# A change to a kernel

A Trainium2 kernel in raw Bass. Each change is traced through the code before it is run; then its result is given, and at the end why.

## The inputs

The reference program's inputs, by name, type and shape:

~~~text
x: float32 [32, 256, 512]
adj: float32 [256, 256]
L0_gnn_wq: float32 [256]
L0_gnn_wk: float32 [256]
L0_gnn_bm: float32 [256]
L1_gnn_W_lang: float32 [512, 512]
L1_gnn_W_grav: float32 [512, 512]
L1_gnn_W_V: float32 [512, 512]
L1_gnn_W_O: float32 [512, 512]
L1_gnn_gate_logit: float32 []
L1_gnn_log_sigma: float32 []
L2_gnn_bias: float32 [512]
L3_gnn_W_lang: float32 [512, 512]
L3_gnn_W_grav: float32 [512, 512]
L3_gnn_W_V: float32 [512, 512]
L3_gnn_W_O: float32 [512, 512]
L3_gnn_gate_logit: float32 []
L3_gnn_log_sigma: float32 []
~~~

## The kernel

This version passes the check below. Parts that the changes do not touch are left out, as marked.

~~~python
from contextlib import ExitStack
import concourse.bass as bass
from concourse import mybir
from concourse.alu_op_type import AluOpType as ALU
F32 = mybir.dt.float32
F32R = mybir.dt.float32r
ACT = mybir.ActivationFunctionType
AX = mybir.AxisListType
P = 128
TILE_ORDER = (2, 1, 0, 3)
U = 512
EPS_LN = 1e-5
EPS_KERNEL = 1e-8
SLOPE = 0.01
DVE_LINKS = 18
def gnn_stack(nc, x, adj, wq, wk, bm, w1l, w1g, w1v, w1o, gate1, sigma1, bias2,
              w3l, w3g, w3v, w3o, gate3, sigma3, out):
    batches, nodes, feats = x.shape
    NT = nodes // P
    FT = feats // P
# ... lines 21 to 24 left out
    with ctx:
        def sbuf(name, shape, dtype=F32):
            return ctx.enter_context(nc.sbuf_tensor(name, shape, dtype))
        def sem(name):
            return ctx.enter_context(nc.semaphore(name))
        def sems(name):
            return [sem(f"{name}{s}") for s in range(2)]
        ident = sbuf("ident", [P, P])
# ... lines 33 to 46 left out
        w_hi = [{k: sbuf(f"w{l}{k}_hi", [P, FT, U], F32R) for k in names} for l in range(2)]
        w_lo = [{k: sbuf(f"w{l}{k}_lo", [P, FT, U], F32R) for k in names} for l in range(2)]
        full = [sbuf(f"full{s}", [P, 8, U]) for s in range(2)]
        X = [f[:, 0:2, :] for f in full]
        CUR = [f[:, 2:4, :] for f in full]
        M = [f[:, 4:8, :] for f in full]
        XS = [sbuf(f"xs{s}", [P, 4, U], F32R) for s in range(2)]
        ZS = [sbuf(f"zs{s}", [P, 8, U], F32R) for s in range(2)]
        VS = [sbuf(f"vs{s}", [P, 4, U], F32R) for s in range(2)]
# ... lines 56 to 75 left out
        psum = [ctx.enter_context(nc.psum_tensor(f"psum{s}", [P, 4, U], F32)) for s in range(2)]
# ... lines 77 to 80 left out
        HTH = [cut(t, 0, 2, nodes) for t in XS]
        HTL = [cut(t, 2, 4, nodes) for t in XS]
        YTH = [cut(t, 2, 4, nodes) for t in ZS]
# ... lines 84 to 86 left out
        ATT = [[f[:, u, :] for u in (6, 7, 7, 5)] for f in full]
        ATH = [[t[:, u, :] for u in range(4)] for t in VS]
        ATL = [[t[:, u, :] for u in (0, 1, 6, 7)] for t in ZS]
        ZH = [[cut(t, 4 * k, 4 * k + 2, nodes) for k in range(2)] for t in ZS]
        ZL = [[cut(t, 4 * k + 2, 4 * k + 4, nodes) for k in range(2)] for t in ZS]
        KTH = [cut(t, 0, 1, nodes) for t in ZS]
        KTL = [cut(t, 1, 2, nodes) for t in ZS]
        def plain(ap):
            return ap.bitcast(F32)
        def halves(row):
            return row.rearrange("p (t m) -> p t m", m=nodes)
# ... lines 98 to 130 left out
        hth_ready = sems("hth_ready")
        htl_ready = sems("htl_ready")
        z_done = sems("z_done")
# ... lines 134 to 139 stand in the diff
        sq_ready = sems("sq_ready")
        rn_ready = sems("rn_ready")
        mat_ready = sems("mat_ready")
# ... lines 143 to 158 left out
        adj_loaded = sem("adj_loaded")
        small_loaded = sem("small_loaded")
        w_loaded = [sem(f"w_loaded{n}") for n in range(8)]
        zeros_ready = sem("zeros_ready")
        ident_ready = sem("ident_ready")
        prep_link = sem("prep_link")
# ... lines 165 to 188 stand in the diff
        w2_full = full[0][:, 5, :].rearrange("p (t m) -> p t m", m=nodes)
        block = ctx.enter_context(nc.Block())
        @block.sync
        def _(sp):
            sp.dma_start(adj_nat, adj.rearrange("(t p) m -> p t m", p=P)).then_inc(adj_loaded, 16)
            for c in range(NT):
                sp.dma_start(adj_rhs[:, c, nodes:nodes + 1],
                             wq[c * P:(c + 1) * P].unsqueeze(1)).then_inc(adj_loaded, 16)
                sp.dma_start(adj_rhs[:, c, nodes + 1:nodes + 2],
                             wk[c * P:(c + 1) * P].unsqueeze(1)).then_inc(adj_loaded, 16)
            for n in range(2):
                src, dst, _, _ = loads[n]
                sp.dma_start(dst, src.rearrange("(t p) d -> p t d", p=P)).then_inc(w_loaded[n], 16)
                if n == 0:
                    sp.dma_start(X[0], x_tiles[:, 0:NT, :]).then_inc(x_loaded[0], 16)
            for c in range(NT):
                sp.dma_start(bm_col[:, c:c + 1],
                             bm[c * P:(c + 1) * P].unsqueeze(1)).then_inc(small_loaded, 16)
            sp.dma_start(bias2_row[:], bias2.unsqueeze(0).to_broadcast([P, U])).then_inc(small_loaded, 16)
            for l, (g, sg) in enumerate(((gate1, sigma1), (gate3, sigma3))):
                sp.dma_start(gate_in[:, l, 0:1], g.unsqueeze(0).to_broadcast([P, 1])).then_inc(small_loaded, 16)
                sp.dma_start(gate_in[:, l, 1:2], sg.unsqueeze(0).to_broadcast([P, 1])).then_inc(small_loaded, 16)
            for n in range(2, 8):
                src, dst, read, reads = loads[n]
                sp.wait_ge(read, reads)
                sp.dma_start(dst, src.rearrange("(t p) d -> p t d", p=P)).then_inc(w_loaded[n], 16)
            def load(s, j):
                sp.dma_start(X[s], x_tiles[:, bass.ds((j * 2 + s) * NT, NT), :]).then_inc(x_loaded[s], 16)
# ... lines 217 to 223 stand in the diff
                    sp.wait_ge(res_ready[s], i * 8 + 2)
                    load(s, i + 1)
                store(0, i)
# ... lines 227 to 229 left out
            for s in range(2):
                sp.wait_ge(stored[s], 16 * TURNS)
        @block.tensor
        def _(pe):
            mm = nc.tensor.matmul
            def product(dst, terms, late=1, wait=None):
                early = [(a[0], a[2]) for a in terms] + [(a[1], a[2]) if late else (a[0], a[3]) for a in terms]
                last = [(a[0], a[3]) if late else (a[1], a[2]) for a in terms]
                for n, (a, b) in enumerate(early):
                    mm(dst, a, b, start=(n == 0), stop=False)
                if wait:
                    pe.wait_ge(*wait)
                for n, (a, b) in enumerate(last):
                    ins = mm(dst, a, b, start=False, stop=(n == len(last) - 1))
                return ins
            def flip(dst, src):
                return mm(dst, src, ident[:], is_transpose=True, start=True, stop=True)
            pe.wait_ge(ident_ready, 1)
            pe.wait_ge(adj_loaded, 16 * 5)
            for c in range(NT):
                for o in range(NT):
                    last = flip(psum[1][:, 3, c * nodes + o * P:c * nodes + (o + 1) * P],
                                adj_nat[:, o, c * P:(c + 1) * P])
# ... lines 253 to 277 stand in the diff
                for t in TILE_ORDER:
                    cols = slice(t * P, (t + 1) * P)
                    product(psum[s][:, t, 0:nodes + 2],
                            [(XH[s][:, c, cols], XL[s][:, c, cols], adj_rhs_hi[:, c, :], adj_rhs_lo[:, c, :])
                             for c in range(NT)],
                            late=0, wait=(xl_ready[s], j + 1) if t == TILE_ORDER[0] else None).then_inc(yt_done[s], 1)
            def k_rows(s, j):
                pe.wait_ge(kmat_ready[s], j + 1)
                for t in range(FT):
                    flip(psum[s][:, 2, t * P:(t + 1) * P], squares(M[s][:, 2, :])[:, t, :])
                flip(psum[s][:, 1, 0:P], M[s][:, 3, 0:P]).then_inc(kb_done[s], 1)
            def aggregate(s, j, tiles, jp=None):
                if jp is not None:
                    pe.wait_ge(res_ready[s], jp * 8 + 7)
                for t in tiles:
                    pe.wait_ge(ath_ready[s], j * 4 + (t + 1))
                    for o, bank in enumerate((3, 0)):
                        for y in (YTH, YTL):
                            mm(psum[s][:, bank, :], y[s][:, t, o * P:(o + 1) * P], ATH[s][t],
                               start=(t == 0 and y is YTH), stop=False)
                    pe.wait_ge(atl_ready[s], j * 4 + (t + 1))
                    for o, bank in enumerate((3, 0)):
                        last = mm(psum[s][:, bank, :], YTH[s][:, t, o * P:(o + 1) * P], ATL[s][t],
                                  start=False, stop=(t == FT - 1))
                        if t == FT - 1:
                            last.then_inc(agg_done[s], 1)
            def softmax_sums(s, j):
                pe.wait_ge(att_sum[s], j * 3 + 3)
                for t in range(FT):
                    last = mm(psum[s][:, 2, t:t + 1], ATT[s][0][:, t * P:(t + 1) * P], ones[:],
                              start=True, stop=True)
                last.then_inc(s_done[s], 1)
            def sum_rows(s, j):
                pe.wait_ge(smat_ready[s], j + 1)
                for t in range(FT):
                    last = flip(psum[s][:, 1, t * P:(t + 1) * P], squares(M[s][:, 3, :])[:, t, :])
                last.then_inc(rb_done[s], 1)
            def transpose_x(s, j, l):
                for h in range(2):
                    for n in range(NT):
                        if h == 0:
                            pe.wait_ge(cur_ready[s], j * 8 + (4 * l + n + 1))
                        for d in range(2):
                            c = (2 * h + d) * P
# ... lines 322 to 367 stand in the diff
                for t in range(4):
                    last = flip(psum[s][:, 0, t * P:(t + 1) * P], squares(M[s][:, 2, :])[:, t, :])
                last.then_inc(bc_done[s], 1)
            def transpose_k(s, j, l, lo_next=None):
# ... lines 372 to 374 left out
                for m in range(NT):
                    for n in range(NT):
                        last = flip(psum[s][:, 3, m * nodes + n * P:m * nodes + (n + 1) * P],
                                    halves(M[s][:, 0, :])[:, n, m * P:(m + 1) * P])
                last.then_inc(kt_done[s], 1)
            def mix_values(s, j, l, lo_next=None):
                pe.wait_ge(kth_ready[s], j * 2 + (l + 1))
                pe.wait_ge(vl_ready[s], j * 4 + (2 * l + 2))
                for n in range(NT):
                    if n == 1 and lo_next is not None:
                        pe.wait_ge(dq_ready[s], lo_next + 1)
                    cols = slice(n * P, (n + 1) * P)
                    product(psum[s][:, n, :],
                            [(KTH[s][:, m, cols], KTL[s][:, m, cols], VH[s][:, m, :], VL[s][:, m, :])
                             for m in range(NT)],
                            late=0, wait=(ktl_ready[s], j * 2 + (l + 1)) if n == 0 else None).then_inc(kv_done[s], 1)
            def layer2(s, j):
                pe.wait_ge(x2h_ready[s], j * 2 + 2)
                for m in range(NT):
                    cols = slice(m * P, (m + 1) * P)
                    product(psum[s][:, 2 + m, :],
                            [(w2_hi[:, n, cols], w2_lo[:, n, cols], XH[s][:, n, :], XL[s][:, n, :])
                             for n in range(NT)],
                            wait=(x2l_ready[s], j * 2 + 2) if m == 0 else None).then_inc(l2_done[s], 1)
            def start():
# ... lines 400 to 467 stand in the diff
                norm_rows(r, j, 1)
                transpose_k(r, j, 1)
# ... lines 470 to 481 left out
            tail(1, e)
        @block.scalar
# ... lines 484 to 497 stand in the diff
                    run(gate_tmp[:, l, 0:1], gate_in[:, l, 0:1], ACT.Exp, scale=-1.0).then_inc(gate_exp, 1)
                    run(inv_s2[l][:], gate_in[:, l, 1:2], ACT.Exp, scale=-2.0).then_inc(gate_exp, 1)
            def split_x(s, j):
                act.wait_ge(x_loaded[s], j * 16 + 16)
                act.wait_ge(v_done[s], j * 4)
                run(XH[s], X[s]).then_inc(xh_ready[s], 1)
            def split_adj_x(s, j):
                for n, t in enumerate(TILE_ORDER):
                    act.wait_ge(yt_done[s], j * 4 + (n + 1))
                    run(YTH[s][:, t, :], psum[s][:, t, 0:nodes]).then_inc(yth_ready[s], 1)
            def softmax_columns(s, j):
                act.wait_ge(dq_ready[s], j + 1)
                run(a_col[s][:], dq[s][:], ACT.Exp)
                run(b_col[s][:], dq[s][:], ACT.Exp, scale=SLOPE).then_inc(cols_exp[s], 1)
            def softmax_row(s, j, row):
                act.wait_ge(rows_ready[s], j * 2 + (row + 1))
                run(M[s][:, 1 - row, :], M[s][:, 1 - row, :], ACT.Exp,
                    scale=(SLOPE - 1.0, 1.0 - SLOPE)[row]).then_inc(rows_exp[s], 1)
# ... lines 516 to 523 left out
            def split_att(s, j, t):
# ... lines 525 to 527 left out
                run(ATH[s][t], ATT[s][t]).then_inc(ath_ready[s], 1)
            def sum_row(s, j):
                act.wait_ge(rb_done[s], j + 1)
                run(M[s][:, 0, :], psum[s][:, 1, :]).then_inc(rrow_ready[s], 1)
            def relu_rows(s, j):
                for o in range(NT):
                    act.wait_ge(scaled_ready[s], j * 2 + (o + 1))
                    run(M[s][:, 1 + o, :], M[s][:, 1 + o, :], ACT.Relu,
                        bias=bm_col[:, o:o + 1]).then_inc(relu_ready[s], 1)
            def split_xt(s, j, l):
                for h in range(2):
                    act.wait_ge(ht_done[s], j * 4 + (2 * l + h + 1))
                    run(XH[s][:, h, :], psum[s][:, 1 + h, :]).then_inc(hth_ready[s], 1)
            def split_z(s, j, l, kind, part):
# ... lines 542 to 547 stand in the diff
            def sq_row(s, j, l):
                act.wait_ge(bc_done[s], j * 2 + (l + 1))
                run(M[s][:, 3, 0:nodes], psum[s][:, 0, nodes:2 * nodes]).then_inc(sqrow_ready[s], 1)
            def gauss(s, j, l):
                m = halves(M[s][:, 1, :])
                for n in range(NT):
                    act.wait_ge(dist_ready[s], j * 4 + (2 * l + n + 1))
                    run(m[:, n, :], m[:, n, :], ACT.Exp, scale=inv_s2[l][:],
                        bias=gbias[s][:, n:n + 1]).then_inc(gauss_ready[s], 1)
            def split_kt(s, j, l):
                act.wait_ge(kt_done[s], j * 2 + (l + 1))
                run(ZS[s][:, 0, :], psum[s][:, 3, :]).then_inc(kth_ready[s], 1)
            def split_x2(s, j):
                for n in range(NT):
                    act.wait_ge(cur_ready[s], j * 8 + (2 + n + 1))
                    run(XH[s][:, n, :], CUR[s][:, n, :]).then_inc(x2h_ready[s], 1)
            def attention_start(s, j):
                softmax_row(s, j, 0)
                low_slope(s, j, 0)
                softmax_row(s, j, 1)
                low_slope(s, j, 1)
                split_att(s, j, 0)
                split_att(s, j, 1)
            def attention_end(s, j):
                for t in (2, 3):
                    low_slope(s, j, t)
# ... lines 574 to 597 stand in the diff
                sq_row(r, jr, 0)
# ... lines 599 to 608 stand in the diff
            def seam_slot(s, js, l, r, jr, jn):
                if jr is not None:
# ... lines 611 to 614 left out
                    gauss(r, jr, 1)
                split_z(s, js, l, 0, 0)
# ... lines 617 to 632 stand in the diff
                split_v(s, js, l, 0)
                split_v(s, js, l, 1)
# ... lines 635 to 653 left out
        def _(dve):
            tt = nc.vector.tensor_tensor
            ts = nc.vector.tensor_scalar
            stt = nc.vector.scalar_tensor_tensor
# ... lines 658 to 662 left out
            def low(dst, src, hi):
                return tt(dst, src, plain(hi), ALU.subtract)
# ... lines 665 to 677 left out
            low(adj_rhs_lo[:], adj_rhs, adj_rhs_hi[:]).then_inc(adj_prep, 1)
            def prepare_adj():
                nc.vector.tensor_copy(adj_off[:], adj_nat)
                link(tt(w2_full, adj_nat, adj_nat, ALU.mult))
                for t in range(NT):
                    blk = slice(t * P, (t + 1) * P)
                    tt(w2_full[:, t, blk], w2_full[:, t, blk], ident[:], ALU.add)
                    link(tt(scratch[t], adj_nat[:, t, blk], ident[:], ALU.mult))
                    link(tt(adj_off[:, t, blk], adj_nat[:, t, blk], scratch[t], ALU.subtract))
                link(nc.vector.tensor_copy(w2_hi[:], w2_full))
                low(w2_lo[:], w2_full, w2_hi[:])
            def prepare_gates():
                dve.wait_ge(gate_exp, 4)
                for l in range(2):
                    link(ts(gate_tmp[:, l, 1:2], gate_tmp[:, l, 0:1], 1.0, None, ALU.add))
# ... lines 693 to 706 stand in the diff
                    ins = nc.vector.bn_stats(stats[s][:, n, :], CUR[s][:, n, :])
                ins.then_inc(stats_ready[s], 1)
                dve.wait_ge(stats_ready[s], j * 4 + (layer + 1))
                nc.vector.tensor_copy(count[s][:], stats[s][:, 0, 0:1])
                for n in range(NT):
                    ins = nc.vector.bn_aggr(mv[s][:, n, :], stats[s][:, n, :])
                ins.then_inc(mean_ready[s], 1)
                dve.wait_ge(mean_ready[s], j * 4 + (layer + 1))
                ts(veps[s][:], mv[s][:, :, 1], EPS_LN, None, ALU.add).then_inc(var_ready[s], 1)
            def normalise(s, j, layer):
                dve.wait_ge(rstd_ready[s], j * 4 + (layer + 1))
                for n in range(NT):
                    ins = ts(CUR[s][:, n, :], CUR[s][:, n, :], mv[s][:, n, 0:1], rstd[s][:, n:n + 1],
                             ALU.subtract, ALU.mult)
                    ins.then_inc(cur_ready[s], 1)
            def split_adj_x(s, j):
                def lo(n):
# ... lines 724 to 753 left out
            def sum_squares(s, j):
                dve.wait_ge(s_done[s], j + 1)
                own(s, j, nc.vector.reciprocal(rsum[s][:], psum[s][:, 2, 0:FT]))
                nc.vector.tensor_copy(squares(M[s][:, 3, :]),
                                      rsum[s][:].unsqueeze(2).to_broadcast([P, FT, P])).then_inc(smat_ready[s], 1)
            def scale_agg(s, j):
                dve.wait_ge(rrow_ready[s], j + 1)
                for o, bank in enumerate((3, 0)):
                    dve.wait_ge(agg_done[s], j * 2 + (o + 1))
                    tt(M[s][:, 1 + o, :], psum[s][:, bank, :], M[s][:, 0, :],
                       ALU.mult).then_inc(scaled_ready[s], 1)
            def add_x(s, j):
                dve.wait_ge(stored[s], j * 16)
                for o in range(NT):
                    dve.wait_ge(relu_ready[s], j * 2 + (o + 1))
                    ins = tt(CUR[s][:, o, :], M[s][:, 1 + o, :], X[s][:, o, :], ALU.add)
                    ins.then_inc(res_ready[s], 1)
            def split_xt(s, j, l):
                for h in range(2):
                    dve.wait_ge(hth_ready[s], j * 4 + (2 * l + h + 1))
                    low(XL[s][:, h, :], psum[s][:, 1 + h, :], XH[s][:, h, :]).then_inc(htl_ready[s], 1)
            def split_z(s, j, l, kind, part):
                dve.wait_ge(zh_ready[s], j * 8 + (4 * l + 2 * kind + part + 1))
                low(ZS[s][:, 4 * kind + 2 + part, :], psum[s][:, (3, 0, 1, 2)[2 * kind + part], :],
                    ZS[s][:, 4 * kind + part, :]).then_inc(zl_ready[s], 1)
            def split_v(s, j, l, n):
# ... lines 780 to 786 stand in the diff
                        1.0, 0.0, ALU.mult, ALU.add, diag[s][:, 0, n:n + 1])
                own(s, j, ins)
                ts(sq_l[s][:], diag[s][:, 0, :], EPS_KERNEL ** 2, None, ALU.max)
            def cosine_start(s):
# ... lines 791 to 797 stand in the diff
                        1.0, 0.0, ALU.mult, ALU.add, diag[s][:, 1, n:n + 1])
                own(s, j, ins)
                own(s, j, ts(rnq[s][:, 1, :], diag[s][:, 1, :], -0.5, None, ALU.mult))
                ts(gbias[s][:], rnq[s][:, 1, :], inv_s2[l][:], None, ALU.mult).then_inc(sq_ready[s], 1)
            def norm_squares(s, j, l):
                dve.wait_ge(rn_ready[s], j * 2 + (l + 1))
                nc.vector.tensor_copy(
                    squares(M[s][:, 2, :]),
                    rnq[s][:].rearrange("p a b -> p (a b)").unsqueeze(2).to_broadcast([P, 4, P])
                ).then_inc(mat_ready[s], 1)
            def kernel_rows(s, j, l):
                dve.wait_ge(sqrow_ready[s], j * 2 + (l + 1))
                for n in range(NT):
                    tt(halves(M[s][:, 1, :])[:, n, :], halves(psum[s][:, 1, :])[:, n, :],
                       M[s][:, 3, 0:nodes], ALU.add).then_inc(dist_ready[s], 1)
                m = halves(M[s][:, 0, :])
                dve.wait_ge(masked_ready[s], j * 2 + (l + 1))
                for n in range(NT):
                    ins = stt(m[:, n, :], psum[s][:, 0, 0:nodes], rnq[s][:, 0, n:n + 1], m[:, n, :],
                              ALU.mult, ALU.mult, accum_out=deg[s][:, 0, n:n + 1])
                ins.then_inc(cos_ready[s], 1)
            def kernel_mix(s, j, l):
                dve.wait_ge(cos_ready[s], j * 2 + (l + 1))
                m, g = halves(M[s][:, 0, :]), halves(M[s][:, 1, :])
                for n in range(NT):
                    dve.wait_ge(gauss_ready[s], j * 4 + (2 * l + n + 1))
                    ins = stt(g[:, n, :], g[:, n, :], 1.0, adj_off[:, n, :], ALU.min, ALU.mult,
# ... lines 825 to 831 left out
                for n in range(NT):
                    ins = stt(m[:, n, :], m[:, n, :], coef[s][:, n:n + 1], g[:, n, :], ALU.mult, ALU.add)
                ins.then_inc(k_ready[s], 1)
            def split_kt(s, j, l):
                dve.wait_ge(kth_ready[s], j * 2 + (l + 1))
                low(ZS[s][:, 1, :], psum[s][:, 3, :], ZS[s][:, 0, :]).then_inc(ktl_ready[s], 1)
            def add_kv(s, j, l, n):
                dve.wait_ge(kv_done[s], j * 4 + (2 * l + n + 1))
                stt(CUR[s][:, n, :], psum[s][:, n, :], rdeg[s][:, 1, n:n + 1], CUR[s][:, n, :],
                    ALU.mult, ALU.add).then_inc(res_ready[s], 1)
            def split_x2(s, j):
                for n in range(NT):
                    dve.wait_ge(x2h_ready[s], j * 2 + (n + 1))
                    low(XL[s][:, n, :], CUR[s][:, n, :], XH[s][:, n, :]).then_inc(x2l_ready[s], 1)
            def add_bias2(s, j):
                for m in range(NT):
# ... lines 848 to 877 stand in the diff
                kernel_rows(r, jr, 0)
                kernel_mix(r, jr, 0)
                split_v(r, jr, 0, 1)
                split_z(s, js, l, 0, 0)
                split_z(s, js, l, 0, 1)
                split_kt(r, jr, 0)
                add_kv(r, jr, 0, 0)
                add_kv(r, jr, 0, 1)
                norm_stats(r, jr, 1)
                split_z(s, js, l, 1, 0)
                normalise(r, jr, 1)
                split_x2(r, jr)
                split_z(s, js, l, 1, 1)
                squares_l(s, js, l)
                add_bias2(r, jr)
                norm_stats(r, jr, 2)
                normalise(r, jr, 2)
                gauss_start(s, js, l)
# ... lines 896 to 901 left out
            def seam_slot(s, js, l, r, jr, jn):
# ... lines 903 to 905 left out
                split_z(s, js, l, 0, 0)
# ... lines 907 to 909 left out
                split_z(s, js, l, 0, 1)
                if jn is not None:
                    softmax_args(r, jn)
                if jr is not None:
# ... lines 914 to 919 stand in the diff
                    attention(r, jn, 0)
                    attention(r, jn, 1)
                if jr is not None:
                    add_kv(r, jr, 1, 1)
# ... lines 924 to 930 stand in the diff
                    attention(r, jn, 2)
                    attention(r, jn, 3)
                    split_att(r, jn, 2)
                    split_att(r, jn, 3)
                if jr is not None:
                    normalise(r, jr, 3)
                split_z(s, js, l, 1, 1)
                if jn is not None:
                    sum_squares(r, jn)
                    scale_agg(r, jn)
                squares_l(s, js, l)
                if jn is not None:
# ... lines 943 to 978 left out
        def _(pool):
# ... lines 980 to 1053 left out
~~~

## The check

Each version is built for the chip and then run in the instruction-level simulator with its race detector on. The run must end, and the outputs must be finite and agree with the reference within bounds. A version can fail by a data race, a semaphore race, a deadlock, NaN or inf, wrong values, a read of memory that it has not written, or a refusal by the build. The simulator fills memory that was never written with NaN and refuses most reads of bytes that still belong to an earlier tile.

## Change 1, to the kernel above

~~~diff
--- before.py
+++ after.py
@@ -134,6 +134,8 @@
         zh_ready = sems("zh_ready")
         zl_ready = sems("zl_ready")
         gram_done = sems("gram_done")
+        gram_copied = sems("gram_copied")
+        sym_done = sems("sym_done")
         v_done = sems("v_done")
         vh_ready = sems("vh_ready")
         vl_ready = sems("vl_ready")
@@ -165,24 +167,34 @@
         prep_pe = sem("prep_pe")
         prep_hi = sem("prep_hi")
         prep_out = sem("prep_out")
-        wv_rounded = sem("wv_rounded")
-        wv_split = sem("wv_split")
+        w_rounded = sem("w_rounded")
+        w_split = sem("w_split")
+        mirror_pe = sem("mirror_pe")
+        mirror_out = sem("mirror_out")
         gate_exp = sem("gate_exp")
         adj_t_done = sem("adj_t_done")
         adj_prep = sem("adj_prep")
-        jobs = [("l", 0), ("o", 0), ("vo", 0), ("g", 0), ("l", 1), ("o", 1), ("vo", 1), ("g", 1)]
+        jobs = [("l", 0), ("g", 0), ("o", 0), ("vo", 0), ("l", 1), ("g", 1), ("o", 1), ("vo", 1)]
         nat_a, nat_b = full[1][:, 0:4, :], full[1][:, 4:8, :]
-        nat = {"l": nat_a, "o": nat_a, "g": nat_b}
-        loads = [(w1l, nat_a, None, 0), (w1v, nat_b, None, 0), (w1o, nat_a, prep_pe, 4), (w1g, nat_b, wv_split, 2),
-                 (w3l, nat_a, prep_pe, 8), (w3v, nat_b, prep_pe, 16), (w3o, nat_a, prep_pe, 20),
-                 (w3g, nat_b, wv_split, 4)]
-        load_of_job = {0: 0, 1: 2, 3: 3, 4: 4, 5: 6, 7: 7}
-        load_of_wv = (1, 5)
-        wv_hi, wv_lo = XS[1], VS[1]
+        nat_o = nat_a
+        loads = [(w1l, nat_a, None, 0), (w1g, nat_b, None, 0), (w1o, nat_a, w_split, 2), (w1v, nat_b, w_split, 4),
+                 (w3l, nat_a, prep_pe, 12), (w3g, nat_b, w_split, 6), (w3o, nat_a, w_split, 8),
+                 (w3v, nat_b, w_split, 10)]
+        load_of_job = {2: 2, 6: 6}
+        parts = [("l", 0), ("g", 1), ("v", 3), ("l", 4), ("g", 5), ("v", 7)]
+        part_nat = {"l": nat_a, "g": nat_b, "v": nat_b}
+        part_hi = {"l": ZS[1][:, 0:4, :], "g": XS[1], "v": XS[1]}
+        part_lo = {"l": ZS[1][:, 4:8, :], "g": VS[1], "v": VS[1]}
+        part_free = (0, 0, 8, 16, 16, 24)
+        split_of_job = {0: 2, 1: 4, 3: 6, 4: 8, 5: 10, 7: 12}
         hi_of = {(k, l): w_hi[l][k] for l in range(2) for k in names}
         lo_of = {(k, l): w_lo[l][k] for l in range(2) for k in names}
         for l in range(2):
             hi_of["o", l], lo_of["o", l] = ZS[1][:, 0:4, :], ZS[1][:, 4:8, :]
+        DIAG_SLOT = ((3, 1), (1, 0), (2, 0), (3, 0))
+        def diag_hi(t, d):
+            a, b = DIAG_SLOT[d]
+            return t[:, a, b * P:(b + 1) * P]
         adj_nat = full[0][:, 2, :].rearrange("p (t m) -> p t m", m=nodes)
         adj_rhs = full[0][:, 3:5, 0:nodes + 2]
         scratch = [full[0][:, 3 + t, U - P:U] for t in range(NT)]
@@ -217,7 +229,7 @@
             def store(s, j):
                 sp.wait_ge(cur_ready[s], j * 8 + 8)
                 sp.dma_start(out_tiles[:, bass.ds((j * 2 + s) * NT, NT), :], CUR[s]).then_inc(stored[s], 16)
-            sp.wait_ge(prep_pe, 24)
+            sp.wait_ge(prep_pe, 28)
             load(1, 0)
             with sp.Fori(0, TURNS - 1) as i:
                 for s in range(2):
@@ -253,25 +265,40 @@
             last.then_inc(adj_t_done, 1)
             def prepare(q):
                 kind, l = jobs[q]
-                if kind == "vo":
-                    pe.wait_ge(prep_out, 4 * q)
-                    pe.wait_ge(wv_split, 2 * l + 2)
+                if kind == "o":
+                    pe.wait_ge(w_loaded[load_of_job[q]], 16)
                 else:
-                    pe.wait_ge(w_loaded[load_of_job[q]], 16)
+                    if kind == "vo":
+                        pe.wait_ge(prep_out, 4 * q)
+                    pe.wait_ge(w_split, split_of_job[q])
                 for t in range(FT):
                     dst = psum[1][:, t, :]
                     if q:
                         pe.wait_ge(prep_out, 4 * (q - 1) + t + 1)
+                        if t:
+                            pe.wait_ge(mirror_out, 3 * (q // 4 * 2 + min(q % 4, 2) - 1) + t)
                     elif t == 3:
                         pe.wait_ge(adj_prep, 1)
                     cols = slice(t * P, (t + 1) * P)
                     if kind == "vo":
-                        last = product(dst, [(wv_hi[:, e, cols], wv_lo[:, e, cols],
-                                              hi_of["o", l][:, e, :], lo_of["o", l][:, e, :]) for e in range(FT)])
+                        a, c = (part_hi["v"], part_lo["v"]), (hi_of["o", l], lo_of["o", l])
+                        last = product(dst, [(a[0][:, e, cols], a[1][:, e, cols], c[0][:, e, :], c[1][:, e, :])
+                                             for e in range(FT)])
+                    elif kind == "o":
+                        for e in range(FT):
+                            last = flip(dst[:, e * P:(e + 1) * P], nat_o[:, e, cols])
                     else:
-                        for e in range(FT):
-                            last = flip(dst[:, e * P:(e + 1) * P], nat[kind][:, e, cols])
+                        hi, lo, rest = part_hi[kind], part_lo[kind], slice(t * P, U)
+                        last = product(dst[:, rest], [(hi[:, e, cols], lo[:, e, cols], hi[:, e, rest], lo[:, e, rest])
+                                                      for e in range(FT)])
                     last.then_inc(prep_pe, 1)
+            def mirror(q):
+                kind, l = jobs[q]
+                for t in range(1, FT):
+                    pe.wait_ge(prep_hi, 4 * q + t)
+                    for e in range(t):
+                        last = flip(psum[1][:, t, e * P:(e + 1) * P], plain(hi_of[kind, l][:, e, t * P:(t + 1) * P]))
+                    last.then_inc(mirror_pe, 1)
             def adj_x(s, j):
                 pe.wait_ge(xh_ready[s], j + 1)
                 pe.wait_ge(cos_ready[s], j * 2)
@@ -322,46 +349,60 @@
                             last = flip(psum[s][:, 1 + h, d * nodes + n * P:d * nodes + (n + 1) * P],
                                         CUR[s][:, n, c:c + P])
                     last.then_inc(ht_done[s], 1)
-            def project(s, j, l, kind, e):
-                bank = (3, 0, 1, 2)[2 * kind + e // 2]
-                dst = psum[s][:, bank, (e % 2) * nodes:(e % 2 + 1) * nodes]
+            def project_bank(s, kind, e):
+                return psum[s][:, (3, 0, 1, 2)[2 * kind + e // 2], (e % 2) * nodes:(e % 2 + 1) * nodes]
+            def project_hi(s, j, l, kind, es):
                 wh, wl = w_hi[l]["lg"[kind]], w_lo[l]["lg"[kind]]
-                cols = slice(e * P, (e + 1) * P)
-                first = kind == 0 and e == 0
-                for h in range(2):
-                    if first:
-                        pe.wait_ge(hth_ready[s], j * 4 + (2 * l + h + 1))
-                    for d in (2 * h, 2 * h + 1):
-                        mm(dst, wh[:, d, cols], HTH[s][:, d, :], start=(d == 0), stop=False)
-                        mm(dst, wl[:, d, cols], HTH[s][:, d, :], start=False, stop=False)
-                for h in range(2):
-                    if first:
-                        pe.wait_ge(htl_ready[s], j * 4 + (2 * l + h + 1))
-                    for d in (2 * h, 2 * h + 1):
-                        last = mm(dst, wh[:, d, cols], HTL[s][:, d, :], start=False, stop=(d == FT - 1))
-                if e % 2:
-                    last.then_inc(z_done[s], 1)
-            def gram(s, j, l, kind, n):
-                if n == 0:
-                    pe.wait_ge(zl_ready[s], j * 8 + (4 * l + 2 * kind + 1))
-                    pe.wait_ge(zh_ready[s], j * 8 + (4 * l + 2 * kind + 2))
-                zh, zl = ZH[s][kind], ZL[s][kind]
-                cols = slice(n * P, (n + 1) * P)
-                hi = [(zh[:, e, cols], zh[:, e, :]) for e in range(FT)]
-                lo = [p for e in range(FT) for p in ((zh[:, e, cols], zl[:, e, :]), (zl[:, e, cols], zh[:, e, :]))]
-                for i, (a, b) in enumerate(hi + lo):
-                    if n == 0 and i == len(hi):
-                        pe.wait_ge(zl_ready[s], j * 8 + (4 * l + 2 * kind + 2))
-                    last = mm(psum[s][:, (3, 1)[kind], n * nodes:(n + 1) * nodes], a, b,
-                              start=(i == 0), stop=(i == 3 * FT - 1))
-                if n == NT - 1:
-                    last.then_inc(gram_done[s], 1)
-            def values(s, j, l, n):
+                for e in es:
+                    cols = slice(e * P, (e + 1) * P)
+                    for d in range(e + 1):
+                        if kind == 0 and d == e and e % 2 == 0:
+                            pe.wait_ge(hth_ready[s], j * 4 + (2 * l + e // 2 + 1))
+                        top = diag_hi(wl, d) if d == e else wh[:, d, cols]
+                        mm(project_bank(s, kind, e), top, HTH[s][:, d, :], start=(d == 0 and e % 2 == 0), stop=False)
+                        mm(project_bank(s, kind, e), wl[:, d, cols], HTH[s][:, d, :], start=False, stop=False)
+            def project_lo(s, j, l, kind, es):
+                wh = w_hi[l]["lg"[kind]]
+                for e in es:
+                    cols = slice(e * P, (e + 1) * P)
+                    for d in range(FT):
+                        if kind == 0 and e == 0 and d % 2 == 0:
+                            pe.wait_ge(htl_ready[s], j * 4 + (2 * l + d // 2 + 1))
+                        last = mm(project_bank(s, kind, e), wh[:, d, cols], HTL[s][:, d, :], start=False,
+                                  stop=(e % 2 == 1 and d == FT - 1))
+                last.then_inc(z_done[s], 1)
+            def gram(s, j, l, kind):
+                pe.wait_ge(zl_ready[s], j * 8 + (4 * l + 2 * kind + 1))
+                pe.wait_ge(zh_ready[s], j * 8 + (4 * l + 2 * kind + 2))
+                bank = psum[s][:, (3, 1)[kind], :]
+                for y in (ZH[s][kind], ZL[s][kind]):
+                    for e in range(FT):
+                        if y is ZL[s][kind] and e == 2:
+                            pe.wait_ge(zl_ready[s], j * 8 + (4 * l + 2 * kind + 2))
+                        for n in range(NT):
+                            last = mm(halves(bank)[:, n, :], y[:, e, n * P:(n + 1) * P], HTH[s][:, e, :],
+                                      start=(y is ZH[s][kind] and e == 0 and n == 0), stop=False)
+                last.then_inc(gram_done[s], 1)
+            def symmetrise(s, j, l, kind):
+                pe.wait_ge(gram_copied[s], j * 4 + (2 * l + kind + 1))
+                bank, half = halves(psum[s][:, (3, 1)[kind], :]), halves(M[s][:, (1, 3)[kind], :])
+                for n in range(NT):
+                    for m in range(NT):
+                        last = mm(bank[:, n, m * P:(m + 1) * P], half[:, m, n * P:(n + 1) * P], ident[:],
+                                  is_transpose=True, start=False, stop=(n == NT - 1 and m == NT - 1))
+                last.then_inc(sym_done[s], 1)
+            def values_terms(s, l, n):
                 cols = slice(n * P, (n + 1) * P)
                 wh, wl = w_hi[l]["vo"], w_lo[l]["vo"]
-                product(psum[s][:, 2 * n, :],
-                        [(HTH[s][:, d, cols], HTL[s][:, d, cols], wh[:, d, :], wl[:, d, :])
-                         for d in range(FT)]).then_inc(v_done[s], 1)
+                return [(HTH[s][:, d, cols], HTL[s][:, d, cols], wh[:, d, :], wl[:, d, :]) for d in range(FT)]
+            def values_head(s, l, n):
+                for i, (xh, xl, wh, wl) in enumerate(values_terms(s, l, n)):
+                    mm(psum[s][:, 2 * n, :], xh, wh, start=(i == 0), stop=False)
+                    mm(psum[s][:, 2 * n, :], xh, wl, start=False, stop=False)
+            def values_tail(s, l, n):
+                for i, (xh, xl, wh, wl) in enumerate(values_terms(s, l, n)):
+                    last = mm(psum[s][:, 2 * n, :], xl, wh, start=False, stop=(i == FT - 1))
+                last.then_inc(v_done[s], 1)
             def norm_rows(s, j, l):
                 pe.wait_ge(mat_ready[s], j * 2 + (l + 1))
                 pe.wait_ge(vl_ready[s], j * 4 + (2 * l + 1))
@@ -400,68 +441,78 @@
                 prepare(0)
                 pe.wait_ge(adj_prep, 1)
                 adj_x(0, 0)
+                mirror(0)
                 prepare(1)
                 k_rows(0, 0)
+                mirror(1)
                 prepare(2)
                 prepare(3)
+                aggregate(0, 0, (0, 1, 2, 3))
                 prepare(4)
-                aggregate(0, 0, (0, 1, 2, 3))
+                softmax_sums(0, 0)
+                mirror(4)
                 prepare(5)
-                softmax_sums(0, 0)
                 sum_rows(0, 0)
+                mirror(5)
                 prepare(6)
                 prepare(7)
                 transpose_x(0, 0, 0)
             def middle_slot(s, js, l, r, jr):
                 norm_rows(r, jr, 0)
-                for e in range(FT):
-                    project(s, js, l, 0, e)
+                project_hi(s, js, l, 0, (0, 1, 2, 3))
+                project_lo(s, js, l, 0, (0, 1))
+                project_lo(s, js, l, 0, (2, 3))
+                project_hi(s, js, l, 1, (0, 1))
+                project_lo(s, js, l, 1, (0, 1))
                 transpose_k(r, jr, 0)
-                project(s, js, l, 1, 0)
+                project_hi(s, js, l, 1, (2, 3))
+                project_lo(s, js, l, 1, (2, 3))
                 mix_values(r, jr, 0)
-                for e in range(1, FT):
-                    project(s, js, l, 1, e)
-                gram(s, js, l, 0, 0)
-                gram(s, js, l, 0, 1)
+                gram(s, js, l, 0)
+                gram(s, js, l, 1)
+                symmetrise(s, js, l, 0)
+                values_head(s, l, 0)
                 layer2(r, jr)
-                gram(s, js, l, 1, 0)
-                gram(s, js, l, 1, 1)
-                values(s, js, l, 0)
+                symmetrise(s, js, l, 1)
+                values_tail(s, l, 0)
+                values_head(s, l, 1)
                 transpose_x(r, jr, 1)
-                values(s, js, l, 1)
+                values_tail(s, l, 1)
             def seam_slot(s, js, l, r, jr, jn):
                 if jr is not None:
                     norm_rows(r, jr, 1)
-                for e in range(3):
-                    project(s, js, l, 0, e)
+                project_hi(s, js, l, 0, (0, 1, 2, 3))
+                project_lo(s, js, l, 0, (0, 1))
                 if jr is None:
                     pe.wait_ge(prep_out, 4 * len(jobs))
                 if jn is not None:
                     adj_x(r, jn)
-                project(s, js, l, 0, 3)
-                project(s, js, l, 1, 0)
+                project_lo(s, js, l, 0, (2, 3))
+                project_hi(s, js, l, 1, (0, 1))
+                project_lo(s, js, l, 1, (0, 1))
                 if jn is not None:
                     k_rows(r, jn)
                 if jr is not None:
                     transpose_k(r, jr, 1, jn)
-                project(s, js, l, 1, 1)
+                project_hi(s, js, l, 1, (2, 3))
+                project_lo(s, js, l, 1, (2, 3))
                 if jr is not None:
                     mix_values(r, jr, 1, jn)
-                project(s, js, l, 1, 2)
-                project(s, js, l, 1, 3)
                 if jn is not None:
                     aggregate(r, jn, (0, 1), jr)
-                gram(s, js, l, 0, 0)
+                gram(s, js, l, 0)
                 if jn is not None:
                     aggregate(r, jn, (2, 3))
                     softmax_sums(r, jn)
-                gram(s, js, l, 0, 1)
+                gram(s, js, l, 1)
+                symmetrise(s, js, l, 0)
+                values_head(s, l, 0)
                 if jn is not None:
                     sum_rows(r, jn)
-                gram(s, js, l, 1, 0)
-                gram(s, js, l, 1, 1)
-                values(s, js, l, 0)
-                values(s, js, l, 1)
+                symmetrise(s, js, l, 1)
+                values_tail(s, l, 0)
+                values_head(s, l, 1)
+                values_tail(s, l, 1)
                 if jn is not None:
                     transpose_x(r, jn, 0)
             def tail(r, j):
@@ -484,14 +535,27 @@
         def _(act):
             def run(dst, src, func=ACT.Copy, **kw):
                 return nc.scalar.activation(dst, src, func, **kw)
+            def split_weight(i):
+                kind, n = parts[i]
+                act.wait_ge(w_loaded[n], 16)
+                if part_free[i]:
+                    act.wait_ge(prep_pe, part_free[i])
+                for h in range(2):
+                    part = slice(2 * h, 2 * h + 2)
+                    run(part_hi[kind][:, part, :], part_nat[kind][:, part, :]).then_inc(w_rounded, 1)
             def prepare(q, tiles=range(FT)):
+                hi, lo = hi_of[jobs[q]], lo_of[jobs[q]]
                 for t in tiles:
                     act.wait_ge(prep_pe, 4 * q + t + 1)
-                    run(hi_of[jobs[q]][:, t, :], psum[1][:, t, :]).then_inc(prep_hi, 1)
-            def round_wv(l):
-                act.wait_ge(w_loaded[load_of_wv[l]], 16)
-                for h in range(2):
-                    run(wv_hi[:, 2 * h:2 * h + 2, :], nat_b[:, 2 * h:2 * h + 2, :]).then_inc(wv_rounded, 1)
+                    if jobs[q][0] in "lg":
+                        run(diag_hi(lo, t), psum[1][:, t, t * P:(t + 1) * P], scale=0.5)
+                        run(hi[:, t, t * P:U], psum[1][:, t, t * P:U]).then_inc(prep_hi, 1)
+                    else:
+                        run(hi[:, t, :], psum[1][:, t, :]).then_inc(prep_hi, 1)
+            def mirror(q):
+                for t in range(1, FT):
+                    act.wait_ge(mirror_pe, 3 * (q // 4 * 2 + q % 4) + t)
+                    run(hi_of[jobs[q]][:, t, 0:t * P], psum[1][:, t, 0:t * P]).then_inc(mirror_out, 1)
             def gates():
                 act.wait_ge(small_loaded, 16 * 7)
                 for l in range(2):
@@ -542,6 +606,9 @@
                 act.wait_ge(z_done[s], j * 8 + (4 * l + 2 * kind + part + 1))
                 run(ZS[s][:, 4 * kind + part, :],
                     psum[s][:, (3, 0, 1, 2)[2 * kind + part], :]).then_inc(zh_ready[s], 1)
+            def copy_gram(s, j, l, kind):
+                act.wait_ge(gram_done[s], j * 4 + (2 * l + kind + 1))
+                run(M[s][:, (1, 3)[kind], :], psum[s][:, (3, 1)[kind], :]).then_inc(gram_copied[s], 1)
             def split_v(s, j, l, n):
                 act.wait_ge(v_done[s], j * 4 + (2 * l + n + 1))
                 run(VH[s][:, n, :], psum[s][:, 2 * n, :]).then_inc(vh_ready[s], 1)
@@ -574,24 +641,31 @@
                 for t in (2, 3):
                     split_att(s, j, t)
             def start():
+                split_weight(0)
                 split_x(0, 0)
                 prepare(0)
-                round_wv(0)
+                split_weight(1)
                 split_adj_x(0, 0)
+                mirror(0)
                 prepare(1)
+                softmax_columns(0, 0)
+                split_weight(2)
+                mirror(1)
+                prepare(2)
+                attention_start(0, 0)
+                attention_end(0, 0)
+                prepare(3)
+                split_weight(3)
                 gates()
-                softmax_columns(0, 0)
-                attention_start(0, 0)
-                prepare(2, (0, 1))
-                attention_end(0, 0)
-                prepare(2, (2, 3))
-                prepare(3)
                 prepare(4)
-                round_wv(1)
+                split_weight(4)
+                mirror(4)
                 prepare(5)
                 sum_row(0, 0)
+                mirror(5)
+                split_weight(5)
+                prepare(6)
                 relu_rows(0, 0)
-                prepare(6)
                 prepare(7)
                 split_xt(0, 0, 0)
             def middle_slot(s, js, l, r, jr):
@@ -599,10 +673,12 @@
                 gauss(r, jr, 0)
                 split_z(s, js, l, 0, 0)
                 split_z(s, js, l, 0, 1)
+                split_z(s, js, l, 1, 0)
                 split_kt(r, jr, 0)
-                split_z(s, js, l, 1, 0)
+                split_z(s, js, l, 1, 1)
+                copy_gram(s, js, l, 0)
+                copy_gram(s, js, l, 1)
                 split_x2(r, jr)
-                split_z(s, js, l, 1, 1)
                 split_v(s, js, l, 0)
                 split_xt(r, jr, 1)
                 split_v(s, js, l, 1)
@@ -617,16 +693,18 @@
                 if jn is not None:
                     split_adj_x(r, jn)
                 split_z(s, js, l, 0, 1)
+                split_z(s, js, l, 1, 0)
                 if jn is not None:
                     softmax_columns(r, jn)
                 if jr is not None:
                     split_kt(r, jr, 1)
                 if jn is not None:
                     attention_start(r, jn)
-                split_z(s, js, l, 1, 0)
+                split_z(s, js, l, 1, 1)
+                copy_gram(s, js, l, 0)
                 if jn is not None:
                     attention_end(r, jn)
-                split_z(s, js, l, 1, 1)
+                copy_gram(s, js, l, 1)
                 if jn is not None:
                     sum_row(r, jn)
                     relu_rows(r, jn)
@@ -693,14 +771,25 @@
                     link(nc.vector.reciprocal(mix[l][:, 0:1], gate_tmp[:, l, 1:2]))
                     link(ts(mix[l][:, 1:2], mix[l][:, 0:1], -1.0, 1.0, ALU.mult, ALU.add))
             def prepare(q, tiles=range(FT)):
+                hi, lo = hi_of[jobs[q]], lo_of[jobs[q]]
                 for t in tiles:
                     dve.wait_ge(prep_hi, 4 * q + t + 1)
-                    low(lo_of[jobs[q]][:, t, :], psum[1][:, t, :], hi_of[jobs[q]][:, t, :]).then_inc(prep_out, 1)
-            def split_wv(l):
+                    if jobs[q][0] in "lg":
+                        own_cols, rest = slice(t * P, (t + 1) * P), slice((t + 1) * P, U)
+                        ins = stt(lo[:, t, own_cols], psum[1][:, t, own_cols], 0.5, plain(diag_hi(lo, t)),
+                                  ALU.mult, ALU.subtract)
+                        if t < FT - 1:
+                            ins = low(lo[:, t, rest], psum[1][:, t, rest], hi[:, t, rest])
+                    else:
+                        ins = low(lo[:, t, :], psum[1][:, t, :], hi[:, t, :])
+                    ins.then_inc(prep_out, 1)
+            def split_weight(i):
+                kind, _ = parts[i]
                 for h in range(2):
-                    dve.wait_ge(wv_rounded, 2 * l + h + 1)
+                    dve.wait_ge(w_rounded, 2 * i + h + 1)
                     part = slice(2 * h, 2 * h + 2)
-                    low(wv_lo[:, part, :], nat_b[:, part, :], wv_hi[:, part, :]).then_inc(wv_split, 1)
+                    low(part_lo[kind][:, part, :], part_nat[kind][:, part, :],
+                        part_hi[kind][:, part, :]).then_inc(w_split, 1)
             def norm_stats(s, j, layer):
                 for n in range(NT):
                     dve.wait_ge(res_ready[s], j * 8 + (2 * layer + n + 1))
@@ -780,7 +869,7 @@
                 dve.wait_ge(vh_ready[s], j * 4 + (2 * l + n + 1))
                 low(VL[s][:, n, :], psum[s][:, 2 * n, :], VH[s][:, n, :]).then_inc(vl_ready[s], 1)
             def squares_l(s, j, l):
-                dve.wait_ge(gram_done[s], j * 4 + (2 * l + 1))
+                dve.wait_ge(sym_done[s], j * 4 + (2 * l + 1))
                 for n in range(NT):
                     ins = nc.vector.tensor_tensor_reduce(
                         squares(M[s][:, 2, :])[:, n, :], psum[s][:, 3, n * (nodes + P):n * (nodes + P) + P], ident[:],
@@ -791,7 +880,7 @@
                 stt(halves(M[s][:, 0, :]), halves(psum[s][:, 3, :]), 0.0, adj_off[:], ALU.max,
                     ALU.mult).then_inc(masked_ready[s], 1)
             def gauss_start(s, j, l):
-                dve.wait_ge(gram_done[s], j * 4 + (2 * l + 2))
+                dve.wait_ge(sym_done[s], j * 4 + (2 * l + 2))
                 for n in range(NT):
                     ins = nc.vector.tensor_tensor_reduce(
                         squares(M[s][:, 2, :])[:, 2 + n, :], psum[s][:, 1, n * (nodes + P):n * (nodes + P) + P], ident[:],
@@ -848,30 +937,34 @@
                     dve.wait_ge(l2_done[s], j * 2 + (m + 1))
                     tt(CUR[s][:, m, :], psum[s][:, 2 + m, :], bias2_row[:], ALU.add).then_inc(res_ready[s], 1)
             def start():
+                split_weight(0)
                 prepare_adj()
                 prepare(0)
-                split_wv(0)
+                split_weight(1)
                 split_adj_x(0, 0)
                 prepare(1)
                 softmax_args(0, 0)
                 softmax_row(0, 0)
+                split_weight(2)
+                prepare(2)
                 for t in (0, 2):
                     attention(0, 0, t)
                     attention(0, 0, t + 1)
                     split_att(0, 0, t)
                     split_att(0, 0, t + 1)
-                    prepare(2, (t, t + 1))
                 prepare(3)
+                split_weight(3)
+                prepare_gates()
                 prepare(4)
-                prepare_gates()
-                split_wv(1)
+                sum_squares(0, 0)
+                split_weight(4)
                 prepare(5)
-                sum_squares(0, 0)
                 scale_agg(0, 0)
+                split_weight(5)
+                prepare(6)
                 add_x(0, 0)
                 norm_stats(0, 0, 0)
                 normalise(0, 0, 0)
-                prepare(6)
                 prepare(7)
                 split_xt(0, 0, 0)
             def middle_slot(s, js, l, r, jr):
@@ -914,6 +1007,7 @@
                     split_kt(r, jr, 1)
                 if jn is not None:
                     softmax_row(r, jn)
+                split_z(s, js, l, 1, 0)
                 if jr is not None:
                     add_kv(r, jr, 1, 0)
                 if jn is not None:
@@ -924,7 +1018,6 @@
                 if jn is not None:
                     split_att(r, jn, 0)
                     split_att(r, jn, 1)
-                split_z(s, js, l, 1, 0)
                 if jr is not None:
                     norm_stats(r, jr, 3)
                 if jn is not None:
~~~

### Trace

1. Inventory, in diff order.
 - New semaphores gram_copied, sym_done.
 - wv_rounded/wv_split become w_rounded/w_split; mirror_pe and mirror_out are added. jobs and loads are redefined, parts and DIAG_SLOT are added; jobs, loads and parts touch full[1], ZS[1], XS[1], VS[1].
 - SP: the gate before load(1, 0) becomes prep_pe >= 28.
 - PE prepare: "l" and "g" become upper-triangle products of split weights; mirror(q) fills lower blocks of psum[1].
 - PE project is split into project_hi/project_lo; gram multiplies Z by HTH and leaves the bank for symmetrise; values is split into head and tail.
 - PE start, middle_slot and seam_slot are reordered.
 - ACT: split_weight, prepare with diag_hi, mirror and copy_gram (M[s] rows 1 and 3); start and both slots are reordered.
 - DVE: prepare, split_weight; squares_l and gauss_start wait on sym_done; start reordered; seam split_z(1,0) moved earlier. DVE middle_slot has no hunk.

2. Weight staging. load 2 (nat_a) waits w_split >= 2, so part 0 has been read by both ACT and DVE. load 3 (nat_b) waits 4, after part 1. load 4 waits prep_pe 12, which ends the flips of job 2. load 5 waits 6, load 6 waits 8, load 7 waits 10: each equals twice the number of parts finished with that buffer. SP is in order and the thresholds rise. load(1, 0) waits 28, the end of job 6, the last reader of nat_a. This closes.

3. Halves in ZS/XS/VS. part_free is (0, 0, 8, 16, 16, 24). Part 2 overwrites XS[1] and VS[1] after job 1 ends (8). Part 3 overwrites ZS[1] after job 3, "vo", ends (16). Part 5 waits for job 5 (24). Job 2 writes "o" into ZS[1] only after prep_pe >= 9, which follows job 0's products. split_of_job gives 2, 4, 6, 8, 10, 12 for jobs 0, 1, 3, 4, 5, 7. DVE's split_weight writes low halves after ACT's w_rounded, and that follows ACT's wait. These counts agree.

4. Who writes the diagonal block? DIAG_SLOT places d = 0..3 at lo rows 3, 1, 2, 3, columns 128:256, 0:128, 0:128, 0:128. These lie below the diagonal, while DVE writes lo[:, t, t*P:]. project_hi reads wl[:, d, cols] only for d <= e, so the slots are never read as low parts. DVE reads plain(diag_hi(lo, t)) after prep_hi, and the ACT write stands before that incrementing instruction. ScalarE is a strict FIFO, though completion of the un-incremented write by then rests on that order; no conflict appears in the counts.

5. Does mirror write a bank still being read? mirror(q) waits prep_hi >= 4q + t, which is the end of tile t-1, then flips into psum[1] bank t, columns 0:t*P. ACT and DVE read bank t at columns t*P:U for tile t. The columns are disjoint, but the bank is shared. For q = 0, t = 3, the wait is prep_hi >= 3, while ACT's read of bank 3 gives 4 and DVE's read gives prep_out 4. For q = 4 only softmax_sums stands between. The Trainium skill's PSUM page states that a TensorE write and another engine's read in one bank and quadrant at once is a collision even on disjoint columns. No printed wait excludes it directly; whether the instructions overlap depends on timing, since adj_x, k_rows and others intervene. It stays a possible fault.

6. mirror_out index: for q = 1, t = 1 the wait is 3*(0+1-1)+1 = 1; for q = 2, 3*(2-1)+1 = 4; for q = 3, 4 again; for q = 4, 3*(2+0-1)+1 = 4; for q = 5, 7; for q = 6 and 7, 10. ACT increments 3 per mirror in order 0, 1, 4, 5, so tile t of the last mirror is covered in each case. Tile 0 has no mirror and needs none.

7. gram and symmetrise arithmetic. Upper blocks with a halved diagonal give T with WᵀW = T + Tᵀ, so gram plus its transpose is the full product. Symmetrise uses is_transpose with start=False on fp32. The skill's PSUM page excludes accumulation for transposes of 1- or 2-byte elements and leaves fp32 open. gram(1) ends with stop=False and symmetrise closes it. No fault is derived here.

8. Seam order. PE: gram 0, aggregate (2,3), softmax_sums, gram 1. ACT: attention_start, split_z(1,1), copy_gram 0, attention_end, copy_gram 1. DVE: split_att 2, 3, normalise(r, 3), split_z(1,1). Attention work precedes gram 1 on all three printed queues, so no cycle shows.

9. Middle slot, ACT. The new order is gauss, split_z(0,0), (0,1), (1,0), split_kt, split_z(1,1), copy_gram(0), copy_gram(1), split_x2(r), split_v. copy_gram(1) waits `gram_done[s], j * 4 + (2 * l + kind + 1)`; with j = 0, l = 0 that is 2. gram_done rises once per gram, so 2 needs gram(s, 0, 0, 1) to end.

10. PE gram kind 1 contains, before its ZL e == 2 matmuls, `pe.wait_ge(zl_ready[s], j * 8 + (4 * l + 2 * kind + 2))`, which is 4. zl_ready[s] is incremented only in DVE split_z, once each for (0,0), (0,1), (1,0), (1,1). Value 4 therefore needs DVE split_z(s, js, l, 1, 1).

11. DVE middle_slot, unchanged: `split_z(s, js, l, 1, 0)`, `normalise(r, jr, 1)`, `split_x2(r, jr)`, `split_z(s, js, l, 1, 1)`. Its split_x2 waits `x2h_ready[s], j * 2 + (n + 1)` for stream r. For jr = 0, n = 0 that is 1. x2h_ready rises only in ACT split_x2, which now stands after copy_gram(1).

12. Could some earlier count free the cycle? s and r have separate semaphores, so x2h_ready[r] is untouched by work on s, and zl_ready[s] is at 3 after (1,0). For general j and l the thresholds shift by exactly the increments made. ACT waits for PE, PE for DVE, DVE for ACT. In the earlier text ACT ran split_x2 before split_z(1,1) and had no gram copy, so the queues agreed; the inserted copy_gram(1) closes the cycle. It is met on every schedule at the first middle slot.

13. Weighing: the bank sharing in mirror is earlier in time but only possible, depending on overlap. The three-engine cycle is certain. The forecast is that the run stops in the first middle slot with ACT at gram_done, PE at zl_ready and DVE at x2h_ready.

Verdict before the run: it deadlocks (chance of passing: 3 in 100).

### Result

The version failed with a data race.

~~~text
PsumBankConflict: PSUM bank conflict (core 0): PE WRITE(psum1) and the earlier Activation READ(psum1) both use PSUM bank 5, partitions 0-31, and nothing orders them: the earlier instruction is Activation instruction #7 and engine PE is only synchronized with Activation instructions through #5.
Prior Instruction I-2486 : ACT Activation out=[dt.float32r@w0l_hi_set+640:[[2048, 128], [1, 384]]] in=[dt.float32@psum1_set+640:[[2048, 128], [1, 384]], 0, 1, 0] func=ActivationFunctionType.Copy  update:S[prep_hi]++1
Current Instruction I-229 :  PE Matmult wait:S[prep_hi]>=1 out=[dt.float32@psum1_set+512:[[2048, 128], [1, 128]]] in=[dt.float32@ident_set:[[128, 128], [1, 128]], dt.float32@w0l_hi_set+128:[[2048, 128], [1, 128]]] start_tensor_calc=True stop_tensor_calc=True is_transpose=True tile_size=(128, 128) tile_position=(0, 0)  update:S[mirror_pe]++1
~~~

## Trying a fix

Step 5 found it: `mirror(0)`, t = 1, waits `prep_hi` >= 1; Activation #7, reading psum1+640 in bank 5, gives 2. The flip needs `prep_out` >= 4q+t+1, which covers both readers. Steps 9–12's cycle lies behind it; moving `split_x2` ahead of `copy_gram(1)` breaks it.

~~~diff
--- before.py
+++ after.py
@@ -296,5 +296,5 @@
                 kind, l = jobs[q]
                 for t in range(1, FT):
-                    pe.wait_ge(prep_hi, 4 * q + t)
+                    pe.wait_ge(prep_out, 4 * q + t + 1)
                     for e in range(t):
                         last = flip(psum[1][:, t, e * P:(e + 1) * P], plain(hi_of[kind, l][:, e, t * P:(t + 1) * P]))
@@ -678,6 +678,6 @@
                 split_z(s, js, l, 1, 1)
                 copy_gram(s, js, l, 0)
+                split_x2(r, jr)
                 copy_gram(s, js, l, 1)
-                split_x2(r, jr)
                 split_v(s, js, l, 0)
                 split_xt(r, jr, 1)
~~~

DVE's increment follows its own read and its wait on ACT's, so each flip comes after both readers, and after the ACT writes it reads. DVE finishes each `prepare(q)` without needing that mirror. With `split_x2` first, DVE reaches `split_z(1, 1)`, gram 1 can end, and no printed queue closes a cycle. Left-out lines, and whether the fp32 transposes accumulate as `symmetrise` expects, remain the main risks; a pass is likelier than not. Chance of passing: 69 in 100.

The patched version stopped with an error in the simulator.

~~~text
RuntimeError: Attempt to read from psum tensor psum0 but that data is in the middle of an accumulation group. 
~~~

### A second try, on top of the first

The run shows the bank conflict gone; a second fault behind it now shows. The message names only psum0, neither bank nor reader. ACT's `copy_gram` reads a bank whose `gram` matmuls all carry `stop=False`: the change closes that group only in `symmetrise`, which waits for the copy. In `project_lo` even e gets no stop on its own columns; the only stop before `split_z` reads them is odd e's, in the same bank. This repair ends every group on its columns before a read, with no second group opened meanwhile in that bank. So `gram` runs one group per n, odd e starts after even e has closed, and `symmetrise` rebuilds each block from the copy, half transposed plus half, in a new closed group, instead of adding to a closed one.

~~~diff
--- before.py
+++ after.py
@@ -352,7 +352,7 @@
             def project_bank(s, kind, e):
                 return psum[s][:, (3, 0, 1, 2)[2 * kind + e // 2], (e % 2) * nodes:(e % 2 + 1) * nodes]
-            def project_hi(s, j, l, kind, es):
+            def project_hi(s, j, l, kind, es, odd=0):
                 wh, wl = w_hi[l]["lg"[kind]], w_lo[l]["lg"[kind]]
-                for e in es:
+                for e in es[odd::2]:
                     cols = slice(e * P, (e + 1) * P)
                     for d in range(e + 1):
@@ -360,9 +360,11 @@
                             pe.wait_ge(hth_ready[s], j * 4 + (2 * l + e // 2 + 1))
                         top = diag_hi(wl, d) if d == e else wh[:, d, cols]
-                        mm(project_bank(s, kind, e), top, HTH[s][:, d, :], start=(d == 0 and e % 2 == 0), stop=False)
+                        mm(project_bank(s, kind, e), top, HTH[s][:, d, :], start=(d == 0), stop=False)
                         mm(project_bank(s, kind, e), wl[:, d, cols], HTH[s][:, d, :], start=False, stop=False)
             def project_lo(s, j, l, kind, es):
                 wh = w_hi[l]["lg"[kind]]
                 for e in es:
+                    if e % 2:
+                        project_hi(s, j, l, kind, (e - 1, e), 1)
                     cols = slice(e * P, (e + 1) * P)
                     for d in range(FT):
@@ -370,5 +372,5 @@
                             pe.wait_ge(htl_ready[s], j * 4 + (2 * l + d // 2 + 1))
                         last = mm(project_bank(s, kind, e), wh[:, d, cols], HTL[s][:, d, :], start=False,
-                                  stop=(e % 2 == 1 and d == FT - 1))
+                                  stop=(d == FT - 1))
                 last.then_inc(z_done[s], 1)
             def gram(s, j, l, kind):
@@ -376,11 +378,12 @@
                 pe.wait_ge(zh_ready[s], j * 8 + (4 * l + 2 * kind + 2))
                 bank = psum[s][:, (3, 1)[kind], :]
-                for y in (ZH[s][kind], ZL[s][kind]):
-                    for e in range(FT):
-                        if y is ZL[s][kind] and e == 2:
-                            pe.wait_ge(zl_ready[s], j * 8 + (4 * l + 2 * kind + 2))
-                        for n in range(NT):
+                for n in range(NT):
+                    for y in (ZH[s][kind], ZL[s][kind]):
+                        for e in range(FT):
+                            if n == 0 and y is ZL[s][kind] and e == 2:
+                                pe.wait_ge(zl_ready[s], j * 8 + (4 * l + 2 * kind + 2))
                             last = mm(halves(bank)[:, n, :], y[:, e, n * P:(n + 1) * P], HTH[s][:, e, :],
-                                      start=(y is ZH[s][kind] and e == 0 and n == 0), stop=False)
+                                      start=(y is ZH[s][kind] and e == 0),
+                                      stop=(y is ZL[s][kind] and e == FT - 1))
                 last.then_inc(gram_done[s], 1)
             def symmetrise(s, j, l, kind):
@@ -389,6 +392,7 @@
                 for n in range(NT):
                     for m in range(NT):
-                        last = mm(bank[:, n, m * P:(m + 1) * P], half[:, m, n * P:(n + 1) * P], ident[:],
-                                  is_transpose=True, start=False, stop=(n == NT - 1 and m == NT - 1))
+                        cols = slice(m * P, (m + 1) * P)
+                        mm(bank[:, n, cols], half[:, m, n * P:(n + 1) * P], ident[:], start=True, stop=False)
+                        last = mm(bank[:, n, cols], ident[:], half[:, n, cols], start=False, stop=True)
                 last.then_inc(sym_done[s], 1)
             def values_terms(s, l, n):
~~~

Every group in `project_lo`, `gram` and `symmetrise` now starts and stops on its own columns before `z_done`, `gram_done` or `sym_done` rises, whether groups are followed by column or by bank. Semaphore counts stay the same, and a later start clears only bits of finished blocks. The sum T plus its transpose is unchanged, by fp32 products with `ident`. Left-out lines and a further hidden fault in the slots remain the risk; a pass is likelier than not. Chance of passing: 75 in 100.

The patched version passed the check.

The run confirms both patches together, in the simulator; the patched version was not run on a chip. The `prep_out` wait cures the conflict. No run tested moving `split_x2`, or any hunk of the second try, alone, and which read met the open group is not shown. Given up: odd e's high products before the `htl_ready` waits, and the in-place transposed sums, since `symmetrise` now issues two matmuls per block.

## Why change 1 failed

Bank and quadrant decide, even at disjoint columns: the message and the Trainium skill's "PSUM — Partial Sum Buffer" say so. Before the change, `start()` rewrote a prepared tile's bank only in a later `prepare`, behind `prep_out`. On a chip an overlap raises `PSUM_COLLISION` and can give wrong data; how often was not run.

The second rule is the simulator's: no read inside an open group. Formerly `project` closed each e, and `gram` each half, before the readers. By the page, the chip allows a synchronised read there, so the second try's regrouping satisfies the simulator and removes no fault shown for a chip.

The trace in hindsight. Step 5 had the fault and misjudged it. It found that "No printed wait excludes it directly", then called the fault possible because "whether the instructions overlap depends on timing". The check asks whether anything orders two accesses, so a missing order is certain to count. Of the two calls it named as intervening, only `adj_x(0, 0)` stands before `mirror(0)`, and the message shows that it brought no order with that read; `k_rows(0, 0)` comes after `mirror(0)`.

Step 13 therefore ranked it below the middle-slot cycle, although `mirror(0)` stands in `start()`, ahead of any slot.

The cycle of steps 9 to 12 holds on a recount, but no run showed it: the race came first, and the first try moved `split_x2(r, jr)` ahead of `copy_gram(s, js, l, 1)`, which the patched version keeps.

Step 2 described its thresholds wrongly, though its conclusion stands: each `w_split` value is twice the number of parts split so far over both buffers, not over that buffer alone (load 3 waits 4 after one part of `nat_b`).

Step 7 saw that "gram(1) ends with stop=False and symmetrise closes it", but did not ask who reads the bank in between. `copy_gram` does, so "No fault is derived here" came too early. The patched version no longer uses transposes with `start=False` in `symmetrise`.

To carry over. When a new TensorE write goes into a PSUM bank that other engines evacuate, check that some wait, its own or another on the path, orders it after every earlier access by each of those engines to the same bank and quadrant, even at disjoint columns, and count a missing order as a failure of this check whatever the timing. When a group's stop is moved later or dropped, check, for this simulator, that no engine reads the group's data while the group is open.
